# A change to a kernel

A Trainium2 kernel in raw Bass. Each change is traced through the code before it is run; then its result is given, and at the end why.

## The inputs

From the reference program:

~~~python
kernel_name = 'mk_gnn_preln_d4_gnn_r16_1c521f'
~~~

The reference program's inputs, by name, type and shape:

~~~text
x: float32 [3125, 256]
src: int32 [103125]
dst: int32 [103125]
edge_attr_18: float32 [103125, 18]
edge_attr_64: float32 [103125, 64]
edge_type_8: int32 [103125]
edge_weight: float32 [103125]
L0_gnn_Wqkv: float32 [256, 512]
L0_gnn_bqkv: float32 [512]
L0_gnn_Wk_rpe: float32 [18, 128]
L0_gnn_bk_rpe: float32 [128]
L0_gnn_Wq_rpe: float32 [18, 128]
L0_gnn_bq_rpe: float32 [128]
L1_gnn_Wq: float32 [256, 256]
L1_gnn_bq: float32 [256]
L1_gnn_Wk: float32 [256, 256]
L1_gnn_bk: float32 [256]
L1_gnn_Wv: float32 [256, 256]
L1_gnn_bv: float32 [256]
L1_gnn_We: float32 [64, 32]
L1_gnn_be: float32 [32]
L1_gnn_Wo: float32 [256, 256]
L1_gnn_bo: float32 [256]
L1_gnn_ln1_g: float32 [256]
L1_gnn_ln1_b: float32 [256]
L1_gnn_ln2_g: float32 [256]
L1_gnn_ln2_b: float32 [256]
L1_gnn_W1: float32 [256, 1024]
L1_gnn_b1: float32 [1024]
L1_gnn_W2: float32 [1024, 256]
L1_gnn_b2: float32 [256]
L1_gnn_alpha: float32 [1]
L1_gnn_beta: float32 [1]
L2_gnn_weight: float32 [8, 256, 256]
L2_gnn_gamma: float32 [256]
L2_gnn_beta: float32 [256]
L3_gnn_W: float32 [256, 256]
L3_gnn_attn_l: float32 [4, 64]
L3_gnn_attn_r: float32 [4, 64]
L3_gnn_bias: float32 [256]
~~~

## The kernel

This version passes the check below. Parts that the changes do not touch are left out, as marked.

~~~python
from contextlib import ExitStack, contextmanager
import concourse.bass as bass
from concourse import mybir
F32 = mybir.dt.float32
BF16 = mybir.dt.bfloat16
I32 = mybir.dt.int32
ALU = mybir.AluOpType
ACT = mybir.ActivationFunctionType
AX_X = mybir.AxisListType.X
P = 128
N, DIM, E = 3125, 256, 103125
BN = P - 2
NB = -(-N // BN)
# ... lines 14 to 27 left out
TB = -(-T // P)
# ... lines 29 to 32 left out
BIG = 1e30
DEN_EPS = 1e-16
GROUP = 5
MOST_HEADS = 16
GROUPS = NB // GROUP
# ... lines 38 to 55 left out
            def sbuf(name, shape, dt=F32):
                return ctx.enter_context(nc.sbuf_tensor(f"{label}_{name}", shape, dt))
            @staticmethod
            def sem(name):
                s = nc.alloc_semaphore(f"{label}_{name}")
                sems.append(s)
                return s
# ... lines 63 to 68 left out
def bc(ap, n):
    return ap.unsqueeze(len(ap.shape)).to_broadcast([*ap.shape, n])
# ... lines 71 to 81 left out
                def link(ins):
                    n[0] += 1
                    ins.then_inc(pool_step, 1)
                    pool.wait_ge(pool_step, n[0])
# ... lines 86 to 119 left out
    ps = C.psum
# ... lines 121 to 125 left out
    H = projected.shape[1]
    FA = A["edge_attr_64"].shape[1]
    HALF = G // 2
    KV = kv0.shape[1]
# ... lines 130 to 152 left out
        weight = ph.sbuf("weight", [P, TI])
# ... lines 154 to 200 left out
        shift = ph.sbuf("shift", [P, 1])
# ... lines 202 to 213 left out
        weights_in = ph.sem("weights_in")
        dve_step = ph.sem("dve_step")
        made = [0]
        def link(dve, ins):
            made[0] += 1
            ins.then_inc(dve_step, 1)
            dve.wait_ge(dve_step, made[0])
# ... lines 221 to 236 left out
            def _(act):
                fill_blank(act, by_src)
# ... lines 239 to 312 left out
            def _(pool):
                pool.memset(x[96:P], 0.0).then_inc(x_cleared, 1)
                pool.wait_ge(x_cleared, 1)
                pool.memset(x[:, NB - 1, :], 0.0).then_inc(x_cleared, 1)
# ... lines 317 to 344 left out
            def _(sp):
                full = (NB - 1) * BN
                sp.wait_ge(x_cleared, 2)
                sp.dma_start(x[0:BN, 0:NB - 1, :], A["x"][0:full].rearrange("(b p) w -> p b w", p=BN)).then_inc(x_in, 16)
                sp.dma_start(x[0:LAST, NB - 1, :], A["x"][full:N]).then_inc(x_in, 16)
                sp.dma_start(qkv_w[:], A["L0_gnn_Wqkv"].rearrange("(k p) n -> p k n", p=P)).then_inc(weights_in, 16)
                sp.dma_start(qkv_b[:], A["L0_gnn_bqkv"].rearrange("(o n) -> o n", o=1).to_broadcast([P, QW + KV])).then_inc(weights_in, 16)
# ... lines 352 to 568 left out
            def vector(dve, j, b, tail):
                u = b % 2
                if not opening(j, b, 2):
                    dve.wait_ge(next_used, at(j, b)(1, 0) - 1)
                position_ones(dve, keys_of[1], next_hi[:, u], next_lo[:, u], bass.ds(at(j, b)(G, 0), G), next_ready)
# ... lines 574 to 654 left out
            def _(dve):
                lay_out(dve, by_dst, ps[0:NB, TABLE, P:2 * P], 1)
                dve.wait_ge(weights_in, 32)
                dve.wait_ge(x_in, 32)
                dve.tensor_scalar(qkv_b[:, 0:QW], qkv_b[:, 0:QW], QSCALE, None, ALU.mult)
            @block.tensor
            def _(pe):
                lay_out_sums(pe, 1)
# ... lines 663 to 665 left out
        shift_ready = ph.sem("shift_ready")
# ... lines 667 to 788 left out
            def _(pe):
                for i, K in enumerate(keys_of):
                    pe.wait_ge(cont_step, 2 * i + 2)
                    for k in range(TB):
                        last = pe.matmul(ps[:, 2 * i + k // 4, P * (k % 4):P * (k % 4) + P],
                                         K.order.cont_key[:, k:k + 1].to_broadcast([P, P]), C.ident[:], start=True, stop=True)
                    last.then_inc(cont_rows, 1)
class Consts:
    pass
def make_constants(nc, ctx):
    def sb(name, shape, dt=F32):
        return ctx.enter_context(nc.sbuf_tensor(name, shape, dt))
    C = Consts()
    C.psum = ctx.enter_context(nc.psum_tensor("banks", [P, 8, 512], F32))
    C.ident, C.ident_b = sb("ident", [P, P]), sb("ident_b", [P, P], BF16)
    C.lower, C.upper = sb("lower", [P, P]), sb("upper", [P, P])
    C.ones, C.to_next = sb("ones", [P, P]), sb("to_next", [P, P])
    C.zeros_b = sb("zeros_b", [P, P], BF16)
    C.iota, C.iota_i, C.iota_b = sb("iota", [P, P]), sb("iota_i", [P, P], I32), sb("iota_b", [P, P], BF16)
    C.columns, C.minus_p = sb("columns", [P, 2, P]), sb("minus_p", [P, 1])
    C.far_blank = sb("far_blank", [P, DIM + 2 * MOST_HEADS])
    C.far_blanked = nc.alloc_semaphore("far_blanked")
    return C
def make_order(nc, ctx, label, attrs, width, **words):
    def sb(name, shape, dt=F32):
        return ctx.enter_context(nc.sbuf_tensor(f"{label}_{name}", shape, dt))
    O = Order(label, attrs, width, **words)
    O.rec = nc.dram_tensor(f"{label}_records", (EP, width), F32, kind="Internal").ap()
# ... lines 817 to 820 left out
    O.blanked = nc.alloc_semaphore(f"{label}_blanked")
# ... lines 822 to 825 left out
def edge_layer(nc, C, L, label, tab, q, acc, weights):
    kind, H, O, koff = L.kind, L.heads, L.order, L.koff
    MW, OW, ps = L.msg_width, L.out_width, C.psum
# ... lines 829 to 831 left out
    HG = G * H
    dh = DIM // H
    QW = L.q_width
# ... lines 835 to 887 left out
        run_max = ph.sbuf("run_max", [HG, P])
# ... lines 889 to 904 left out
        weights_in = ph.sem("weights_in")
# ... lines 906 to 1180 left out
                def exponentials(j, b):
                    act.wait_ge(below_done, at(j, b)(1, 1))
                    act.activation(expo[:], below[:], ACT.Exp).then_inc(exp_done, 1)
# ... lines 1184 to 1405 left out
def relation_sums(nc, C, O, label, tab, acc):
# ... lines 1407 to 1409 left out
    ps = C.psum
    BUFS = BUFS2
# ... lines 1412 to 1434 left out
        rows = ph.sbuf("rows", [P, BUFS, G, DIM])
# ... lines 1436 to 1515 left out
class Parts:
    def __init__(self, ph, L, far_dram):
        H, OW = L.heads, L.out_width
        self.far_dram = far_dram
        self.conts = ph.sbuf("conts", [P, TB, OW])
        self.same = ph.sbuf("same", [P, TRI, P])
        self.sums = ph.sbuf("sums", [P, TB, OW])
        self.dump_i = ph.sbuf("dump_i", [P, TB], I32)
        self.dump = ph.sbuf("dump", [P, TB])
        self.at_last = ph.sbuf("at_last", [P, TB])
# ... lines 1526 to 1536 stand in the diff
        self.conts_in = ph.sem("conts_in")
        self.max_turned = ph.sem("max_turned")
        self.row_ready = ph.sem("row_ready")
        self.conts_scaled = ph.sem("conts_scaled")
# ... lines 1541 to 1543 left out
        self.conts_ready = ph.sem("conts_ready")
        self.node_step = ph.sem("node_step")
# ... lines 1546 to 1556 stand in the diff
        self.max_row = sbuf("max_row", [H, TB * P])
        self.run_max = sbuf("run_max", [H, TB * P])
        self.factor = sbuf("factor", [P, TB, H])
# ... lines 1560 to 1562 left out
def same_column(k, i):
# ... lines 1564 to 1571 stand in the diff
            last = pe.matmul(C.psum[:, FAR_BANKS[k % len(FAR_BANKS)], 0:L.msg_width], S.same[:, same_column(k, i), :],
                             S.conts[:, i, 0:L.msg_width], start=(i == 0), stop=(i == k))
        last.then_inc(S.conts_summed, 1)
def move_parts(act, C, L, S):
    for k in range(TB):
        act.wait_ge(S.conts_summed, k + 1)
        act.copy(S.sums[:, k, 0:L.msg_width], C.psum[:, FAR_BANKS[k % len(FAR_BANKS)], 0:L.msg_width]).then_inc(S.sums_ready, 1)
def store_parts(pool, C, S):
    pool.wait_ge(C.far_blanked, 16 * len(C.far_tables))
    pool.wait_ge(S.node_step, 3)
    for k in range(TB):
        pool.wait_ge(S.sums_ready, k + 1)
        pool.indirect_dma_start(S.far_dram, bass.IndirectOffsetOnAxis(ap=S.row_i[:, k:k + 1], axis=0), S.sums[:, k, :], None
                                ).then_inc(S.far_out, 16)
def load_parts(sp, S):
    sp.wait_ge(S.far_out, 16 * TB)
# ... lines 1588 to 1594 stand in the diff
                             ).then_inc(S.node_step, 1)
    dve.wait_ge(S.node_step, 1)
    dve.scalar_tensor_tensor(out=S.spare[:], in0=S.of_node[:], scalar=0.0, in1=S.dump[:], op0=ALU.is_equal, op1=ALU.mult
                             ).then_inc(S.node_step, 1)
    dve.wait_ge(S.node_step, 2)
    dve.scalar_tensor_tensor(out=S.row_i[:], in0=S.of_node[:], scalar=-1.0, in1=S.spare[:], op0=ALU.add, op1=ALU.add
                             ).then_inc(S.node_step, 1)
def members(g):
# ... lines 1603 to 1637 stand in the diff
    own, far = home[:, group_of(g), :], S.far[:, group_of(g), :]
    heads = lambda t: t[:, :, 0:DIM].rearrange("p b (h d) -> p b h d", h=H)
    dve.wait_ge(S.conts_scaled, 1 + 2 * g + 2)
    dve.tensor_tensor(heads(own), heads(own), bc(S.dens[:, 0], dh), ALU.mult).then_inc(done, 1)
    dve.tensor_tensor(heads(far), heads(far), bc(S.dens[:, 1], dh), ALU.mult).then_inc(done, 1)
# ... lines 1643 to 1649 stand in the diff
        pass
    @staticmethod
    def gpsimd(pool):
# ... lines 1653 to 1658 stand in the diff
        pass
def split_parts(nc, C, L, ph, S, beside=Alone):
    H, O, MW, OW, ps = L.heads, L.order, L.msg_width, L.out_width, C.psum
    dh = DIM // H
    with ph.block() as block:
        @block.gpsimd
        def _(pool):
            pool.memset(S.conts[:, TB - 1, :], 0.0).then_inc(S.cleared, 1)
# ... lines 1667 to 1675 stand in the diff
            sp.wait_ge(S.cleared, 1)
            sp.dma_start(S.conts[:, 0:TB - 1, 0:OW],
# ... lines 1678 to 1683 stand in the diff
            for k in range(TB):
                last = pe.transpose(ps[0:H, k // 4, P * (k % 4):P * (k % 4) + P], S.conts[:, k, MW:MW + H], C.ident[:])
            last.then_inc(S.max_turned, 1)
            pe.wait_ge(S.row_ready, 1)
# ... lines 1688 to 1698 stand in the diff
            def link(ins):
# ... lines 1700 to 1726 stand in the diff
            link(dve.tensor_tensor(node, node, O.cont_all[:], ALU.mult))
# ... lines 1728 to 1733 stand in the diff
        self.stats = ph.sbuf(f"{name}_stats", [P, NB, 6])
        self.moments = ph.sbuf(f"{name}_moments", [P, NB, 2])
        self.root = ph.sbuf(f"{name}_root", [P, 3, NB])
        self.shift = ph.sbuf(f"{name}_shift", [P, NB])
        self.measured = ph.sem(f"{name}_measured")
        self.root_done = ph.sem(f"{name}_root_done")
        self.shift_ready = ph.sem(f"{name}_shift_ready")
# ... lines 1741 to 1746 left out
        last = dve.bn_aggr(out=M.moments[:, b, :], in_=M.stats[:, b, :])
# ... lines 1748 to 1759 left out
def join_and_project(nc, C, L, label, far_dram, home, x, tables, x_kept, h_kept, ln, weights, key_bias, q_scale, heads):
    ps, O = C.psum, L.order
    KV = 2 * DIM
    TURNED = 2
    KV_BANK, Q_BANK = (4, 6), (5, 7)
    with phase(nc, label) as ph:
        S = Parts(ph, L, far_dram)
# ... lines 1767 to 1770 left out
        weight = ph.sbuf("weight", [P, 2, KV + DIM])
# ... lines 1772 to 1785 stand in the diff
        turned = ph.sem("turned")
# ... lines 1787 to 1792 left out
        class Weights:
# ... lines 1794 to 1803 left out
            def tensor(pe):
                pe.wait_ge(vectors_in, 32)
                pe.wait_ge(weights_in, 112)
                for bank, cols in ((KV_BANK[0], slice(0, KV)), (Q_BANK[0], slice(KV, KV + DIM))):
                    for k in range(2):
                        last = pe.matmul(ps[:, bank, 0:cols.stop - cols.start], offset[:, k:k + 1].to_broadcast([P, P]), weight[:, k, cols],
                                         start=(k == 0), stop=(k == 1))
# ... lines 1811 to 1823 stand in the diff
                dve.tensor_tensor(bias[:, KV:KV + DIM], ps[:, Q_BANK[0], 0:DIM], bias[:, KV:KV + DIM], ALU.add).then_inc(bias_step, 1)
                dve.wait_ge(bias_step, 2)
                keys = bias[:, 0:DIM].rearrange("p (h d) -> p h d", h=heads)
                dve.tensor_tensor(keys, keys, key_more[:].unsqueeze(1).to_broadcast([P, heads, DIM // heads]), ALU.add).then_inc(bias_step, 1)
                dve.tensor_scalar(bias[:, KV:KV + DIM], bias[:, KV:KV + DIM], q_scale, None, ALU.mult).then_inc(bias_step, 1)
        S.split_tiles(L, ph.sbuf)
        split_parts(nc, C, L, ph, S, Weights)
# ... lines 1831 to 1847 stand in the diff
                for u in range(3):
                    sp.wait_ge(stored[u], 16 * len(range(u, NB, 3)))
            @block.tensor
            def _(pe):
# ... lines 1852 to 1858 left out
                def multiply(b):
# ... lines 1860 to 1863 left out
                    for k in range(2):
                        pe.matmul(ps[:, KV_BANK[b % 2], :], hn_t[:, b % 2, k, :], weight[:, k, 0:KV], start=(k == 0), stop=(k == 1))
# ... lines 1866 to 1874 stand in the diff
                    for i in range(GROUP):
# ... lines 1876 to 1879 left out
            def _(act):
                def copy_turned(t, i):
# ... lines 1882 to 1884 left out
                    act.wait_ge(turned, b + 1)
# ... lines 1886 to 1897 stand in the diff
                    if inside:
                        roots(act, M1, g)
                    copy_turned(t, 3)
                    if inside:
                        act.wait_ge(M1.shift_ready, 2 * g + 2)
# ... lines 1903 to 1908 left out
                    if inside:
                        roots(act, M2, g)
                        act.wait_ge(M2.shift_ready, 2 * g + 2)
                        if g >= 2:
                            act.wait_ge(turned, GROUP * (g - 1))
                        for i, b in enumerate(members(g)):
                            act.activation(hn[:, g % 2, i, :], h[:, g % 2, i, :], ACT.Identity, bias=M2.shift[:, b:b + 1],
                                           scale=M2.root[:, 2, b:b + 1]).then_inc(hn_ready, 1)
# ... lines 1917 to 1923 stand in the diff
                    b = GROUP * (t - 1) + i
                    dve.wait_ge(mult_done, b + 1)
# ... lines 1926 to 1953 stand in the diff
                            dve.wait_ge(h_ready, b + 1)
                            measure(dve, M2, b, h[:, g % 2, i, :])
                        variances(dve, M2, g)
                    evacuate(t, 4)
                    if inside:
                        shifts(dve, M2, g)
# ... lines 1960 to 1963 left out
def join_and_forward(nc, C, L, label, far_dram, home, x, rel, x_kept, h_kept, out_w, out_b, alpha_dram, ln, w1, b1, w2, b2, beta_dram, rel_w):
    ps, O = C.psum, L.order
    FB = w1.shape[1] // P
# ... lines 1967 to 1971 left out
    RESULT = (4, 7)
    CHUNK_BANK = (7, 5, 6, 4)
    SLOTS = 6
    with phase(nc, label) as ph:
        S = Parts(ph, L, far_dram)
        M1, M2 = Norm(ph, "affine"), Norm(ph, "relu")
        weight_o, bias_o = ph.sbuf("weight_o", [P, 2, DIM]), ph.sbuf("bias_o", [P, DIM])
        weight1, bias1 = ph.sbuf("weight1", [P, 2, FB * P]), ph.sbuf("bias1", [P, FB])
        weight2, bias2 = ph.sbuf("weight2", [P, FB, DIM]), ph.sbuf("bias2", [P, DIM])
        weight_r = ph.sbuf("weight_r", [P, 2, R * DIM])
        alpha, beta = ph.sbuf("alpha", [P, 1]), ph.sbuf("beta", [P, 1])
        gain, offset = ph.sbuf("gain", [P, 2]), ph.sbuf("offset", [P, 2])
        y = ph.sbuf("y", [P, 2, GROUP, DIM])
        turned_t = ph.sbuf("turned_t", [P, 3, 2, P])
        vectors_in = ph.sem("vectors_in")
        weights_in = ph.sem("weights_in")
        relations_in = ph.sem("relations_in")
        offset_done = ph.sem("offset_done")
        weights_scaled = ph.sem("weights_scaled")
        bias_ready = ph.sem("bias_ready")
# ... lines 1992 to 1997 left out
        bias_added = ph.sem("bias_added")
# ... lines 1999 to 2012 left out
        class Weights(Alone):
            @staticmethod
            def sync(sp):
                with nc.allow_non_contiguous_dma(reason="vectors with an element per row of the weights"):
                    for tile, v in ((gain, ln[0]), (offset, ln[1])):
                        sp.dma_start(tile[:], v.rearrange("(k p) -> p k", p=P)).then_inc(vectors_in, 16)
                    sp.dma_start(bias1[:], b1.rearrange("(f p) -> p f", p=P)).then_inc(vectors_in, 16)
                for tile, v in ((alpha, alpha_dram), (beta, beta_dram)):
                    sp.dma_start(tile[:], v.rearrange("(o n) -> o n", o=1).to_broadcast([P, 1])).then_inc(vectors_in, 16)
                for tile, v in ((bias_o, out_b), (bias2, b2)):
                    sp.dma_start(tile[:], v.rearrange("(o n) -> o n", o=1).to_broadcast([P, DIM])).then_inc(vectors_in, 16)
                for tile, w in ((weight1, w1), (weight_o, out_w), (weight2, w2)):
# ... lines 2025 to 2030 stand in the diff
        yn = ph.sbuf("yn", [P, 3, DIM])
        h2 = ph.sbuf("h2", [P, 3, DIM])
        hidden = ph.sbuf("hidden", [P, 2, FB, P])
        stage = ph.sbuf("stage", [P, SLOTS, CHUNK])
        with ph.block() as block:
            @block.gpsimd
            def _(pool):
                def add_bias(g):
# ... lines 2039 to 2052 stand in the diff
                for k in range(2):
                    pool.tensor_scalar(weight1[:, k, :], weight1[:, k, :], gain[:, k:k + 1], None, ALU.mult).then_inc(weights_scaled, 1)
                pool.wait_ge(x_in, 16)
                for g in range(GROUPS):
                    pool.tensor_tensor(x[:, group_of(g), :], x[:, group_of(g), :], bias2[:].unsqueeze(1).to_broadcast([P, GROUP, DIM]), ALU.add
# ... lines 2058 to 2060 left out
                    pool.tensor_tensor(x[:, group_of(g), :], x[:, group_of(g), :], y[:, g % 2], ALU.add).then_inc(xy_ready, 1)
                    if g + 2 < GROUPS:
# ... lines 2063 to 2069 stand in the diff
                for g in range(GROUPS):
                    if g + 2 < GROUPS:
# ... lines 2072 to 2082 left out
            def _(pe):
# ... lines 2084 to 2132 left out
                def chunks(b, t):
                    pe.wait_ge(turned_copied, t + 1)
                    for c in range(CHUNKS):
                        if count["tables"]:
                            pe.wait_ge(staged, CHUNKS * (b - 1) + c + 1)
                        for k in range(2):
                            last = pe.matmul(ps[:, CHUNK_BANK[c], :], turned_t[:, t % 3, k, :], weight_r[:, k, CHUNK * c:CHUNK * c + CHUNK],
# ... lines 2140 to 2158 stand in the diff
                        banks_free()
                        for b in members(g):
# ... lines 2161 to 2186 left out
            def _(act):
# ... lines 2188 to 2195 left out
                def norm_y(b):
                    act.wait_ge(M1.shift_ready, 2 * (b // GROUP) + 2)
                    act.activation(yn[:, b % 3, :], y[:, b // GROUP % 2, b % GROUP, :], ACT.Identity, bias=M1.shift[:, b:b + 1],
                                   scale=M1.root[:, 2, b:b + 1]).then_inc(yn_ready, 1)
                def gelus(b):
                    if b >= 2:
                        act.wait_ge(forward_done, b - 1)
                    for f in range(FB):
                        if f % FH == 0:
                            act.wait_ge(hidden_mult, 2 * b + f // FH + 1)
                        act.activation(hidden[:, b % 2, f, :], ps[:, HIDDEN + f // FH, P * (f % FH):P * (f % FH) + P], ACT.Gelu,
                                       bias=bias1[:, f:f + 1]).then_inc(hidden_ready, 1)
# ... lines 2208 to 2211 left out
                def evacuate(b):
                    for c in range(CHUNKS):
                        n = CHUNKS * b + c
                        act.wait_ge(chunk_done, n + 1)
# ... lines 2216 to 2227 stand in the diff
                            norm_x(first - GROUP)
                            norm_x(first - GROUP + 1)
                        if g < 3:
                            roots(act, M1, g)
                    elif stage_name == "forward":
# ... lines 2233 to 2249 left out
                    elif stage_name == "tables":
                        copy_turned(chunk_done, CHUNKS * first + CHUNKS)
                        for b in members(g):
# ... lines 2253 to 2256 left out
                            evacuate(b)
                            if b == first and 3 <= g + 1 < GROUPS:
                                roots(act, M1, g + 1)
                            if b == first + 1 and g + 1 < GROUPS:
                                norm_y(GROUP * (g + 1))
# ... lines 2262 to 2277 stand in the diff
                            dve.tensor_tensor(y[:, g % 2, i, :], ps[:, RESULT[b % 2], 0:DIM], y[:, g % 2, i, :], ALU.add).then_inc(y_ready, 1)
                        for i, b in enumerate(members(g)):
# ... lines 2280 to 2292 left out
def batch_norm_and_tables(nc, C, label, agg, x, right, feat, gamma_dram, beta_dram, w_dram, att_l_dram, att_r_dram):
    ps = C.psum
    H = att_l_dram.shape[0]
    DH = DIM // H
    WIDE = DIM + 2 * H
# ... lines 2298 to 2306 left out
        weight = ph.sbuf("weight", [P, 2, WIDE])
# ... lines 2308 to 2312 left out
        shift = ph.sbuf("shift", [P, NB])
# ... lines 2314 to 2318 left out
        weights_in = ph.sem("weights_in")
# ... lines 2320 to 2335 left out
        shift_ready = ph.sem("shift_ready")
# ... lines 2337 to 2345 left out
            def _(pool):
                pool.memset(valid[:], 1.0).then_inc(valid_set, 1)
                pool.wait_ge(valid_set, 1)
                pool.affine_select(out=valid[:], in_=valid[:], compare_op=ALU.is_gt, fill=0.0, base=LAST,
                                   pattern=[[0, 1]], channel_multiplier=-1).then_inc(valid_set, 1)
                for b in range(NB):
                    pool.wait_ge(staged, b + 1)
                    pool.tensor_copy(right[:, b, :], stage[:, b % 3, H + DIM:WIDE]).then_inc(right_kept, 1)
# ... lines 2354 to 2418 left out
                def evacuate(b):
                    act.wait_ge(mult_done, b + 1)
                    if b >= 3:
                        act.wait_ge(stored[b % 3], 16 * (b // 3))
                        act.wait_ge(right_kept, b - 2)
                    act.copy(stage[:, b % 3, :], ps[:, PRODUCT + b % 4, 0:WIDE]).then_inc(staged, 1)
# ... lines 2425 to 2499 left out
def combine(nc, C, L, label, far_dram, home, target, bias_dram, out):
    O = L.order
    with phase(nc, label) as ph:
        S = Parts(ph, L, far_dram)
        bias = ph.sbuf("bias", [P, DIM])
        bias_in = ph.sem("bias_in")
        bias_added = ph.sem("bias_added")
        x_added = ph.sem("x_added")
        stored = ph.sem("stored")
        class Bias(Alone):
            @staticmethod
# ... lines 2511 to 2530 stand in the diff
                    sp.dma_start(out[b0 * BN:(b0 + blocks) * BN].rearrange("(b p) w -> p b w", p=BN), target[0:BN, b0:b0 + blocks, :]
# ... lines 2532 to 2551 stand in the diff
                    dve.tensor_tensor(rows, rows, home[:, group_of(g), 0:DIM], ALU.add).then_inc(x_added, 1)
def build(nc, A, out):
    with ExitStack() as ctx:
        C = make_constants(nc, ctx)
        by_src = make_order(nc, ctx, "by_src", 18, 24, one=18, seg=19, lo=20, idx=21)
        by_dst = make_order(nc, ctx, "by_dst", 32, 40, seg=32, lo=33, idx=34, rel=35, weight=36)
        C.orders = (by_src, by_dst)
        x = ctx.enter_context(nc.sbuf_tensor("x", [P, NB, DIM], F32))
        def table(name, rows, cols):
            return nc.dram_tensor(name, (rows, cols), F32, kind="Internal").ap()
        build_constants(nc, C)
        C.ends = table("ends", TB * P, DIM + 2 * MOST_HEADS)
        C.far_tables = [(heads, table(f"far{i}", FAR_ROWS + TB * P, DIM + 2 * heads))
                        for i, heads in enumerate((16, 8, A["L3_gnn_attn_l"].shape[0]))]
# ... lines 2566 to 2568 left out
        L = Layer(0, H0, by_src, P, P)
        with nc.sbuf_tensor("acc0", [P, NB, L.out_width], F32) as acc:
# ... lines 2571 to 2576 left out
            x_kept, h_kept = (nc.dram_tensor(name, (P, NB, DIM), F32, kind="Internal").ap() for name in ("x1_kept", "h1_kept"))
            join_and_project(nc, C, L, "tables1", far0, acc, x, kv1, x_kept, h_kept, (A["L1_gnn_ln1_g"], A["L1_gnn_ln1_b"]),
                             [(A[f"L1_gnn_W{c}"], A[f"L1_gnn_b{c}"]) for c in "qkv"], A["L1_gnn_be"], (DIM // H1) ** -0.5, H1)
        L = Layer(1, H1, by_dst, DIM, DIM)
        with nc.sbuf_tensor("acc1", [P, NB, L.out_width], F32) as acc:
# ... lines 2582 to 2589 left out
        L = Layer(3, H3, by_dst, H3, H3)
        with nc.sbuf_tensor("right3", [P, NB, H3], F32) as right:
# ... lines 2592 to 2595 left out
            with nc.sbuf_tensor("acc3", [P, NB, L.out_width], F32) as acc:
# ... lines 2597 to 2619 left out
~~~

## The check

Each version is built for the chip and then run in the instruction-level simulator with its race detector on. The run must end, and the outputs must be finite and agree with the reference within bounds. A version can fail by a data race, a semaphore race, a deadlock, NaN or inf, wrong values, a read of memory that it has not written, or a refusal by the build. The simulator fills memory that was never written with NaN and refuses most reads of bytes that still belong to an earlier tile.

## Change 1, to the kernel above

~~~diff
--- before.py
+++ after.py
@@ -1526,11 +1526,10 @@
         self.of_node, self.spare = ph.sbuf("of_node", [P, TB]), ph.sbuf("spare", [P, TB])
         self.row_i = ph.sbuf("row_i", [P, TB], I32)
         self.far = ph.sbuf("far", [P, NB, OW])
-        self.shift = ph.sbuf("shift", [P, 2, GROUP, H])
-        self.most = ph.sbuf("most", [P, GROUP, H])
+        self.shift = ph.sbuf("shift", [P, 2, NB, H])
+        self.most = ph.sbuf("most", [P, NB, H])
         self.dens = ph.sbuf("dens", [P, 2, GROUP, H])
         self.inverse = ph.sbuf("inverse", [P, 2, GROUP, H])
-        self.scale = ph.sbuf("scale", [P, 2, GROUP, H])
         self.cleared = ph.sem("cleared")
         self.far_cleared = ph.sem("far_cleared")
         self.dump_ready = ph.sem("dump_ready")
@@ -1546,11 +1545,10 @@
         self.conts_summed = ph.sem("conts_summed")
         self.sums_ready = ph.sem("sums_ready")
         self.far_out = ph.sem("far_out")
-        self.far_in = [ph.sem(f"far_in{g}") for g in range(GROUPS)]
+        self.far_in = ph.sem("far_in")
         self.shift_ready = ph.sem("shift_ready")
         self.scale_ready = ph.sem("scale_ready")
         self.post_step = ph.sem("post_step")
-        self.joined = ph.sem("joined")
     def split_tiles(self, L, sbuf):
         H = L.heads
         self.cont_pen = sbuf("cont_pen", [H, TB * P + 1])
@@ -1564,8 +1562,8 @@
     return i * TB - i * (i - 1) // 2 + k - i
 def sum_parts(pe, C, L, S):
     pe.wait_ge(S.same_ready, TB)
-    pe.wait_ge(S.conts_ready, 2)
     for k in range(TB):
+        pe.wait_ge(S.conts_ready, k + 2)
         if k >= len(FAR_BANKS):
             pe.wait_ge(S.sums_ready, k + 1 - len(FAR_BANKS))
         for i in range(k + 1):
@@ -1588,7 +1586,7 @@
     sp.wait_ge(S.far_cleared, 1)
     for g in range(GROUPS):
         rows = S.far_dram[GROUP * g * BN:GROUP * (g + 1) * BN, :]
-        sp.dma_start(S.far[0:BN, group_of(g), :], rows.rearrange("(b p) w -> p b w", p=BN)).then_inc(S.far_in[g], 16)
+        sp.dma_start(S.far[0:BN, group_of(g), :], rows.rearrange("(b p) w -> p b w", p=BN)).then_inc(S.far_in, 16)
 def rows_of_parts(dve, S):
     dve.wait_ge(S.dump_ready, 2)
     dve.scalar_tensor_tensor(out=S.of_node[:], in0=S.at_last[:], scalar=BLANK_SEG, in1=S.at_last[:], op0=ALU.is_lt, op1=ALU.mult
@@ -1603,35 +1601,34 @@
     return range(GROUP * g, GROUP * g + GROUP)
 def group_of(g):
     return slice(GROUP * g, GROUP * g + GROUP)
-def group_exponentials(act, S, g):
-    act.wait_ge(S.shift_ready, 2 * g + 2)
-    if g:
-        act.wait_ge(S.joined, g)
-    act.activation(S.scale[:], S.shift[:], ACT.Exp).then_inc(S.scale_ready, 1)
-def group_maxima(dve, L, S, home, g):
+def exponentials(act, S):
+    act.wait_ge(S.shift_ready, 2)
+    act.activation(S.shift[:], S.shift[:], ACT.Exp).then_inc(S.scale_ready, 1)
+def maxima(dve, L, S, home):
     H, MW = L.heads, L.msg_width
-    own, far = home[:, group_of(g), :], S.far[:, group_of(g), :]
-    dve.wait_ge(S.far_in[g], 16)
-    dve.tensor_tensor(S.most[:], far[:, :, MW:MW + H], own[:, :, MW:MW + H], ALU.max).then_inc(S.post_step, 1)
-    dve.wait_ge(S.post_step, 5 * g + 1)
-    dve.tensor_tensor(S.shift[:, 0], own[:, :, MW:MW + H], S.most[:], ALU.subtract).then_inc(S.shift_ready, 1)
-    dve.tensor_tensor(S.shift[:, 1], far[:, :, MW:MW + H], S.most[:], ALU.subtract).then_inc(S.shift_ready, 1)
+    own, far = home[:, :, MW:MW + H], S.far[:, :, MW:MW + H]
+    dve.wait_ge(S.far_in, 16 * GROUPS)
+    dve.tensor_tensor(S.most[:], far, own, ALU.max).then_inc(S.post_step, 1)
+    dve.wait_ge(S.post_step, 1)
+    dve.tensor_tensor(S.shift[:, 0], own, S.most[:], ALU.subtract).then_inc(S.shift_ready, 1)
+    dve.tensor_tensor(S.shift[:, 1], far, S.most[:], ALU.subtract).then_inc(S.shift_ready, 1)
 def group_scales(dve, L, S, home, has_edges, g):
     H, MW = L.heads, L.msg_width
     own, far = home[:, group_of(g), :], S.far[:, group_of(g), :]
-    made = [5 * g + 1]
+    scale, most = S.shift[:, :, group_of(g), :], S.most[:, group_of(g), :]
+    made = [4 * g + 1]
     def link(ins):
         made[0] += 1
         ins.then_inc(S.post_step, 1)
         dve.wait_ge(S.post_step, made[0])
-    dve.wait_ge(S.scale_ready, g + 1)
-    dve.tensor_tensor(S.dens[:, 0], own[:, :, DIM:MW], S.scale[:, 0], ALU.mult)
-    link(dve.tensor_tensor(S.dens[:, 1], far[:, :, DIM:MW], S.scale[:, 1], ALU.mult))
-    link(dve.scalar_tensor_tensor(out=S.most[:], in0=S.dens[:, 0], scalar=DEN_EPS, in1=S.dens[:, 1], op0=ALU.add, op1=ALU.add))
-    link(dve.reciprocal(S.inverse[:, 0], S.most[:]))
+    dve.wait_ge(S.scale_ready, 1)
+    dve.tensor_tensor(S.dens[:, 0], own[:, :, DIM:MW], scale[:, 0], ALU.mult)
+    link(dve.tensor_tensor(S.dens[:, 1], far[:, :, DIM:MW], scale[:, 1], ALU.mult))
+    link(dve.scalar_tensor_tensor(out=most, in0=S.dens[:, 0], scalar=DEN_EPS, in1=S.dens[:, 1], op0=ALU.add, op1=ALU.add))
+    link(dve.reciprocal(S.inverse[:, 0], most))
     link(dve.tensor_tensor(S.inverse[:, 1], S.inverse[:, 0], bc(has_edges[:, group_of(g)], H), ALU.mult))
-    dve.tensor_tensor(S.dens[:, 0], S.scale[:, 0], S.inverse[:, 1], ALU.mult).then_inc(S.conts_scaled, 1)
-    dve.tensor_tensor(S.dens[:, 1], S.scale[:, 1], S.inverse[:, 1], ALU.mult).then_inc(S.conts_scaled, 1)
+    dve.tensor_tensor(S.dens[:, 0], scale[:, 0], S.inverse[:, 1], ALU.mult).then_inc(S.conts_scaled, 1)
+    dve.tensor_tensor(S.dens[:, 1], scale[:, 1], S.inverse[:, 1], ALU.mult).then_inc(S.conts_scaled, 1)
 def group_join(dve, L, S, home, g, done, extra=0):
     H = L.heads
     dh = DIM // H
@@ -1643,7 +1640,6 @@
     dve.wait_ge(done, (3 + extra) * g + 2)
     dve.tensor_tensor(own[:, :, 0:DIM], own[:, :, 0:DIM], far[:, :, 0:DIM], ALU.add).then_inc(done, 1)
     dve.wait_ge(done, (3 + extra) * g + 3)
-    dve.sem_inc(S.joined, 1)
 class Alone:
     @staticmethod
     def sync(sp):
@@ -1653,6 +1649,9 @@
         pass
     @staticmethod
     def tensor(pe):
+        pass
+    @staticmethod
+    def scalar(act):
         pass
     @staticmethod
     def vector(dve):
@@ -1667,9 +1666,7 @@
             pool.iota(S.dump_i[:], pattern=[[P, TB]], base=FAR_ROWS + 1, channel_multiplier=1).then_inc(S.dump_ready, 1)
             pool.wait_ge(S.dump_ready, 1)
             pool.tensor_copy(S.dump[:], S.dump_i[:]).then_inc(S.dump_ready, 1)
-            pool.wait_ge(S.dump_ready, 2)
-            pool.memset(S.far[96:P], 0.0).then_inc(S.far_cleared, 1)
-            pool.wait_ge(S.far_cleared, 1)
+            store_parts(pool, C, S)
             beside.gpsimd(pool)
         @block.sync
         def _(sp):
@@ -1678,6 +1675,7 @@
                          C.ends[0:(TB - 1) * P, 0:OW].rearrange("(b p) w -> p b w", p=P)).then_inc(S.conts_in, 16)
             sp.dma_start(S.conts[0:TLAST, TB - 1, 0:OW], C.ends[(TB - 1) * P:T, 0:OW]).then_inc(S.conts_in, 16)
             beside.sync(sp)
+            load_parts(sp, S)
         @block.tensor
         def _(pe):
             pe.wait_ge(S.conts_in, 32)
@@ -1688,11 +1686,16 @@
             for k in range(TB):
                 last = pe.transpose(ps[:, 2, H * k:H * k + H], S.max_row[:, P * k:P * k + P], C.ident[0:H, 0:H])
             last.then_inc(S.max_turned, 1)
+            sum_parts(pe, C, L, S)
             beside.tensor(pe)
         @block.scalar
         def _(act):
+            act.copy(S.far[96:P].rearrange("p b w -> p (b w)"), C.far_blank[96:P, 0:1].to_broadcast([P - 96, NB * OW])
+                     ).then_inc(S.far_cleared, 1)
             act.wait_ge(S.conts_scaled, 1)
             act.activation(S.factor[:], S.below[:], ACT.Exp).then_inc(S.factor_done, 1)
+            move_parts(act, C, L, S)
+            beside.scalar(act)
         @block.vector
         def _(dve):
             made = [0]
@@ -1700,27 +1703,28 @@
                 made[0] += 1
                 ins.then_inc(S.dve_step, 1)
                 dve.wait_ge(S.dve_step, made[0])
-            link(dve.memset(S.cont_pen[:], -BIG))
+            dve.memset(S.cont_pen[:, 0:1], -BIG)
+            dve.memset(S.cont_pen[:, TB * P:TB * P + 1], -BIG)
             link(dve.tensor_tensor(S.cont_pen[:, 1:TB * P], O.cont_all[0:H, 1:TB * P], O.cont_all[0:H, 0:TB * P - 1], ALU.not_equal))
             link(dve.tensor_scalar(S.cont_pen[:, 1:TB * P], S.cont_pen[:, 1:TB * P], -BIG, None, ALU.mult))
-            dve.wait_ge(S.max_turned, 1)
-            dve.tensor_copy(S.max_row[:, 0:512], ps[0:H, 0, :])
-            link(dve.tensor_copy(S.max_row[:, 512:TB * P], ps[0:H, 1, 0:TB * P - 512]))
-            link(dve.tensor_tensor_scan(S.run_max[:], S.cont_pen[:, 0:TB * P], S.max_row[:], -BIG, ALU.add, ALU.max))
-            dve.tensor_tensor_scan(S.max_row[:, ::-1], S.cont_pen[:, 1:TB * P + 1][:, ::-1], S.run_max[:, ::-1], -BIG,
-                                   ALU.add, ALU.max).then_inc(S.row_ready, 1)
             for i in range(TB):
                 first = same_column(i, i)
                 dve.tensor_scalar(S.same[:, first:first + TB - i, :].rearrange("p k e -> p (k e)"), O.cont_all[:, P * i:TB * P],
                                   O.cont_key[:, i:i + 1], None, ALU.is_equal).then_inc(S.same_ready, 1)
+            dve.wait_ge(S.max_turned, 1)
+            turned_max = ps[0:H, 0:2, :].rearrange("h b e -> h (b e)")[:, 0:TB * P]
+            link(dve.tensor_tensor_scan(S.run_max[:], S.cont_pen[:, 0:TB * P], turned_max, -BIG, ALU.add, ALU.max))
+            dve.tensor_tensor_scan(S.max_row[:, ::-1], S.cont_pen[:, 1:TB * P + 1][:, ::-1], S.run_max[:, ::-1], -BIG,
+                                   ALU.add, ALU.max).then_inc(S.row_ready, 1)
             dve.wait_ge(S.max_turned, 2)
             turned = ps[:, 2, 0:TB * H].rearrange("p (k h) -> p k h", k=TB)
             dve.tensor_tensor(S.below[:], S.conts[:, :, MW:MW + H], turned, ALU.subtract).then_inc(S.conts_scaled, 1)
             dve.tensor_copy(S.sums[:, :, MW:MW + H], turned)
             dve.wait_ge(S.factor_done, 1)
-            v = S.conts[:, :, 0:DIM].rearrange("p k (h d) -> p k h d", h=H)
-            dve.tensor_tensor(v, v, bc(S.factor[:], dh), ALU.mult).then_inc(S.conts_ready, 1)
             dve.tensor_tensor(S.conts[:, :, DIM:MW], S.conts[:, :, DIM:MW], S.factor[:], ALU.mult).then_inc(S.conts_ready, 1)
+            for k in range(TB):
+                v = S.conts[:, k, 0:DIM].rearrange("p (h d) -> p h d", h=H)
+                dve.tensor_tensor(v, v, bc(S.factor[:, k, :], dh), ALU.mult).then_inc(S.conts_ready, 1)
             node = S.node_row[:]
             dve.tensor_tensor(node[:, 0:TB * P - 1], O.cont_all[:, 0:TB * P - 1], O.cont_all[:, 1:TB * P], ALU.not_equal)
             link(dve.memset(node[:, TB * P - 1:TB * P], 1.0))
@@ -1728,6 +1732,7 @@
             by_tile = node.rearrange("p (k e) -> p k e", k=TB)
             link(dve.tensor_tensor(by_tile, by_tile, C.ident[:].unsqueeze(1).to_broadcast([P, TB, P]), ALU.mult))
             link(dve.tensor_reduce(S.at_last[:], by_tile, AX_X, ALU.add))
+            rows_of_parts(dve, S)
             beside.vector(dve)
 class Norm:
     def __init__(self, ph, name):
@@ -1772,14 +1777,16 @@
         bias = ph.sbuf("bias", [P, KV + DIM])
         key_more = ph.sbuf("key_more", [P, DIM // heads])
         gain, offset = ph.sbuf("gain", [P, 2]), ph.sbuf("offset", [P, 2])
+        gain_q = ph.sbuf("gain_q", [P, 2])
         stage = ph.sbuf("stage", [P, 3, KV])
         weights_in = ph.sem("weights_in")
         vectors_in = ph.sem("vectors_in")
         offset_done = ph.sem("offset_done")
         weights_scaled = ph.sem("weights_scaled")
+        gain_ready = ph.sem("gain_ready")
         bias_step = ph.sem("bias_step")
         x_added = ph.sem("x_added")
-        x_stored = ph.sem("x_stored")
+        x_stored = [ph.sem(f"x_stored{u}") for u in range(2)]
         h_ready = ph.sem("h_ready")
         h_stored = ph.sem("h_stored")
         hn_ready = ph.sem("hn_ready")
@@ -1811,13 +1818,19 @@
                 last.then_inc(offset_done, 1)
             @staticmethod
             def gpsimd(pool):
-                pool.wait_ge(offset_done, 1)
+                pass
+            @staticmethod
+            def scalar(act):
+                act.wait_ge(offset_done, 1)
+                act.wait_ge(gain_ready, 1)
                 for k in range(2):
-                    pool.tensor_scalar(weight[:, k, 0:KV], weight[:, k, 0:KV], gain[:, k:k + 1], None, ALU.mult).then_inc(weights_scaled, 1)
-                    pool.tensor_scalar(weight[:, k, KV:KV + DIM], weight[:, k, KV:KV + DIM], gain[:, k:k + 1], q_scale, ALU.mult, ALU.mult
+                    for cols, factor in ((slice(0, KV), gain), (slice(KV, KV + DIM), gain_q)):
+                        act.activation(weight[:, k, cols], weight[:, k, cols], ACT.Identity, bias=C.far_blank[:, 0:1], scale=factor[:, k:k + 1]
                                        ).then_inc(weights_scaled, 1)
             @staticmethod
             def vector(dve):
+                dve.wait_ge(vectors_in, 32)
+                dve.tensor_scalar(gain_q[:], gain[:], q_scale, None, ALU.mult).then_inc(gain_ready, 1)
                 dve.wait_ge(weights_in, 112)
                 dve.wait_ge(offset_done, 1)
                 dve.tensor_tensor(bias[:, 0:KV], ps[:, KV_BANK[0], :], bias[:, 0:KV], ALU.add).then_inc(bias_step, 1)
@@ -1831,17 +1844,16 @@
         with ph.block() as block:
             @block.gpsimd
             def _(pool):
-                store_parts(pool, C, S)
                 for g in range(GROUPS):
                     pool.wait_ge(x_added, 4 * g + 4)
-                    pool.dma_start(x_kept[:, group_of(g), :], x[:, group_of(g), :]).then_inc(x_stored, 16)
+                    pool.dma_start(x_kept[:, group_of(g), :], x[:, group_of(g), :]).then_inc(x_stored[g % 2], 16)
                     pool.wait_ge(h_ready, GROUP * g + GROUP)
                     pool.dma_start(h_kept[:, group_of(g), :], h[:, g % 2]).then_inc(h_stored, 16)
-                pool.wait_ge(x_stored, 16 * GROUPS)
+                for u in range(2):
+                    pool.wait_ge(x_stored[u], 16 * len(range(u, GROUPS, 2)))
                 pool.wait_ge(h_stored, 16 * GROUPS)
             @block.sync
             def _(sp):
-                load_parts(sp, S)
                 for b in range(NB):
                     sp.wait_ge(staged, b + 1)
                     sp.dma_start(tables[b * BN:b * BN + BN, :], stage[0:BN, b % 3, :]).then_inc(stored[b % 3], 16)
@@ -1866,9 +1878,9 @@
                     for k in range(2):
                         last = pe.matmul(ps[:, Q_BANK[b % 2], 0:DIM], hn_t[:, b % 2, k, :], weight[:, k, KV:KV + DIM], start=(k == 0), stop=(k == 1))
                     last.then_inc(mult_done, 1)
-                sum_parts(pe, C, L, S)
                 pe.wait_ge(weights_scaled, 4)
                 pe.wait_ge(S.sums_ready, TB)
+                pe.wait_ge(bias_step, 2)
                 for g in range(GROUPS):
                     b0 = GROUP * g
                     turn(b0)
@@ -1886,12 +1898,10 @@
                     if b >= 2:
                         act.wait_ge(mult_done, b - 1)
                     act.copy(hn_t[:, b % 2], ps[:, TURNED + b % 2, 0:2 * P].rearrange("p (k e) -> p k e", k=2)).then_inc(turned_copied, 1)
-                move_parts(act, C, L, S)
+                exponentials(act, S)
                 for t in range(GROUPS + 1):
                     g = t
                     inside = g < GROUPS
-                    if inside:
-                        group_exponentials(act, S, g)
                     copy_turned(t, 0)
                     copy_turned(t, 1)
                     copy_turned(t, 2)
@@ -1917,7 +1927,7 @@
             @block.vector
             def _(dve):
                 dve.wait_ge(bias_step, 4)
-                rows_of_parts(dve, S)
+                maxima(dve, L, S, home)
                 def evacuate(t, i):
                     if t < 1:
                         return
@@ -1926,28 +1936,26 @@
                     if b >= 3:
                         dve.wait_ge(stored[b % 3], 16 * (b // 3))
                     dve.tensor_tensor(stage[:, b % 3, :], ps[:, KV_BANK[b % 2], :], bias[:, 0:KV], ALU.add).then_inc(staged, 1)
-                    dve.wait_ge(x_stored, 16 * (b // GROUP) + 16)
+                    dve.wait_ge(x_stored[b // GROUP % 2], 16 * (b // GROUP // 2) + 16)
                     dve.tensor_tensor(x[:, b, :], ps[:, Q_BANK[b % 2], 0:DIM], bias[:, KV:KV + DIM], ALU.add).then_inc(q_kept, 1)
                 for t in range(GROUPS + 1):
                     g = t
                     inside = g < GROUPS
                     if inside:
-                        group_maxima(dve, L, S, home, g)
                         group_scales(dve, L, S, home, O.has_edges, g)
-                    evacuate(t, 0)
-                    if inside:
                         group_join(dve, L, S, home, g, x_added, 1)
                         rows = x[:, group_of(g), :]
                         dve.tensor_tensor(rows, rows, home[:, group_of(g), 0:DIM], ALU.add).then_inc(x_added, 1)
-                    evacuate(t, 1)
+                    evacuate(t, 0)
                     if inside:
                         dve.wait_ge(x_added, 4 * g + 4)
                         for b in members(g):
                             measure(dve, M1, b, x[:, b, :])
                         variances(dve, M1, g)
-                    evacuate(t, 2)
+                    evacuate(t, 1)
                     if inside:
                         shifts(dve, M1, g)
+                    evacuate(t, 2)
                     evacuate(t, 3)
                     if inside:
                         for i, b in enumerate(members(g)):
@@ -2025,6 +2033,26 @@
                     sp.dma_start(tile[:], w.rearrange("(k p) n -> p k n", p=P)).then_inc(weights_in, 16)
                 load_h(sp, 0)
                 load_h(sp, 1)
+            @staticmethod
+            def gpsimd(pool):
+                pool.wait_ge(vectors_in, 112)
+                pool.wait_ge(weights_in, 48)
+                pool.tensor_scalar(weight_o[:], weight_o[:], alpha[:], None, ALU.mult).then_inc(weights_scaled, 1)
+                pool.tensor_scalar(bias_o[:], bias_o[:], alpha[:], None, ALU.mult).then_inc(weights_scaled, 1)
+                pool.tensor_scalar(bias2[:], bias2[:], beta[:], None, ALU.mult).then_inc(weights_scaled, 1)
+            @staticmethod
+            def tensor(pe):
+                pe.wait_ge(vectors_in, 112)
+                pe.wait_ge(weights_in, 48)
+                for f in range(FB):
+                    for k in range(2):
+                        last = pe.matmul(ps[:, RESULT[0], f:f + 1], weight1[:, k, f * P:f * P + P], offset[:, k:k + 1],
+                                         start=(k == 0), stop=(k == 1))
+                last.then_inc(offset_done, 1)
+            @staticmethod
+            def vector(dve):
+                dve.wait_ge(offset_done, 1)
+                dve.tensor_tensor(bias1[:], ps[:, RESULT[0], 0:FB], bias1[:], ALU.add).then_inc(bias_ready, 1)
         with ExitStack() as split:
             S.split_tiles(L, lambda name, shape: split.enter_context(nc.sbuf_tensor(f"{label}_{name}", shape, F32)))
             split_parts(nc, C, L, ph, S, Weights)
@@ -2039,14 +2067,8 @@
                     pool.wait_ge(h_in[g % 2], 16 * (g // 2) + 16)
                     pool.tensor_tensor(y[:, g % 2], y[:, g % 2], bias_o[:].unsqueeze(1).to_broadcast([P, GROUP, DIM]), ALU.add
                                        ).then_inc(bias_added, 1)
-                pool.wait_ge(vectors_in, 112)
-                pool.wait_ge(weights_in, 48)
-                pool.tensor_scalar(weight_o[:], weight_o[:], alpha[:], None, ALU.mult).then_inc(weights_scaled, 1)
-                pool.tensor_scalar(bias_o[:], bias_o[:], alpha[:], None, ALU.mult).then_inc(weights_scaled, 1)
-                pool.tensor_scalar(bias2[:], bias2[:], beta[:], None, ALU.mult).then_inc(weights_scaled, 1)
                 pool.wait_ge(weights_scaled, 3)
                 add_bias(0)
-                store_parts(pool, C, S)
                 add_bias(1)
                 pool.tensor_scalar(weight2[:], weight2[:], beta[:], None, ALU.mult).then_inc(weights_scaled, 1)
                 pool.wait_ge(offset_done, 1)
@@ -2063,7 +2085,6 @@
                         add_bias(g + 2)
             @block.sync
             def _(sp):
-                load_parts(sp, S)
                 sp.dma_start(x[:], x_kept).then_inc(x_in, 16)
                 for r in range(R):
                     sp.dma_start(weight_r[:, :, r * DIM:r * DIM + DIM], rel_w[r].rearrange("(k p) n -> p k n", p=P)).then_inc(relations_in, 16)
@@ -2140,19 +2161,11 @@
                                              start=(k == 0), stop=(k == 1))
                         last.then_inc(chunk_done, 1)
                     count["tables"] += 1
-                sum_parts(pe, C, L, S)
                 for stage_name, g in stages_of_forward():
                     first, last_block = GROUP * g, GROUP * g + GROUP - 1
                     if stage_name == "out":
                         if g == 0:
                             pe.wait_ge(S.sums_ready, TB)
-                            pe.wait_ge(vectors_in, 112)
-                            pe.wait_ge(weights_in, 48)
-                            for f in range(FB):
-                                for k in range(2):
-                                    last = pe.matmul(ps[:, RESULT[0], f:f + 1], weight1[:, k, f * P:f * P + P], offset[:, k:k + 1],
-                                                     start=(k == 0), stop=(k == 1))
-                            last.then_inc(offset_done, 1)
                             pe.wait_ge(bias_ready, 1)
                             pe.wait_ge(weights_scaled, 3)
                         t = turn_out(first)
@@ -2216,12 +2229,10 @@
                         if n >= SLOTS:
                             act.wait_ge(stored[n % SLOTS], 16 * (n // SLOTS))
                         act.copy(stage[:, n % SLOTS, :], ps[:, CHUNK_BANK[c], :]).then_inc(staged, 1)
-                move_parts(act, C, L, S)
+                exponentials(act, S)
                 for stage_name, g in stages_of_forward():
                     first, last_block = GROUP * g, GROUP * g + GROUP - 1
-                    if stage_name == "join":
-                        group_exponentials(act, S, g)
-                    elif stage_name == "out":
+                    if stage_name == "out":
                         for b in members(g):
                             copy_turned(out_done, b + 1)
                         if g:
@@ -2262,16 +2273,12 @@
                                 norm_y(GROUP * (g + 1) + 1)
             @block.vector
             def _(dve):
-                rows_of_parts(dve, S)
+                maxima(dve, L, S, home)
                 for stage_name, g in stages_of_forward():
                     if stage_name == "join":
-                        group_maxima(dve, L, S, home, g)
                         group_scales(dve, L, S, home, O.has_edges, g)
                         group_join(dve, L, S, home, g, joined_rows)
                     elif stage_name == "out":
-                        if g == 0:
-                            dve.wait_ge(offset_done, 1)
-                            dve.tensor_tensor(bias1[:], ps[:, RESULT[0], 0:FB], bias1[:], ALU.add).then_inc(bias_ready, 1)
                         dve.wait_ge(bias_added, g + 1)
                         for i, b in enumerate(members(g)):
                             dve.wait_ge(out_done, b + 1)
@@ -2511,20 +2518,16 @@
             def sync(sp):
                 sp.dma_start(bias[:], bias_dram.rearrange("(o n) -> o n", o=1).to_broadcast([P, DIM])).then_inc(bias_in, 16)
             @staticmethod
-            def gpsimd(pool):
-                pool.wait_ge(bias_in, 16)
+            def vector(dve):
+                dve.wait_ge(bias_in, 16)
                 for g in range(GROUPS):
                     group = target[:, group_of(g), :]
-                    pool.tensor_tensor(group, group, bias[:].unsqueeze(1).to_broadcast([P, GROUP, DIM]), ALU.add).then_inc(bias_added, 1)
+                    dve.tensor_tensor(group, group, bias[:].unsqueeze(1).to_broadcast([P, GROUP, DIM]), ALU.add).then_inc(bias_added, 1)
         S.split_tiles(L, ph.sbuf)
         split_parts(nc, C, L, ph, S, Bias)
         with ph.block() as block:
-            @block.gpsimd
-            def _(pool):
-                store_parts(pool, C, S)
             @block.sync
             def _(sp):
-                load_parts(sp, S)
                 for g in range(GROUPS):
                     b0, blocks = g * GROUP, GROUP - (g == GROUPS - 1)
                     sp.wait_ge(x_added, 4 * g + 4)
@@ -2532,20 +2535,14 @@
                                  ).then_inc(stored, 16)
                 sp.dma_start(out[(NB - 1) * BN:N], target[0:LAST, NB - 1, :]).then_inc(stored, 16)
                 sp.wait_ge(stored, 16 * (GROUPS + 1))
-            @block.tensor
-            def _(pe):
-                sum_parts(pe, C, L, S)
             @block.scalar
             def _(act):
-                move_parts(act, C, L, S)
-                for g in range(GROUPS):
-                    group_exponentials(act, S, g)
+                exponentials(act, S)
             @block.vector
             def _(dve):
-                rows_of_parts(dve, S)
+                maxima(dve, L, S, home)
                 dve.wait_ge(bias_added, GROUPS)
                 for g in range(GROUPS):
-                    group_maxima(dve, L, S, home, g)
                     group_scales(dve, L, S, home, O.has_edges, g)
                     group_join(dve, L, S, home, g, x_added, 1)
                     rows = target[:, group_of(g), :]
~~~

### Trace

1. Hunks in order.
 - Parts: `shift` and `most` grow to NB columns, `scale` goes, `far_in` becomes one semaphore, `joined` goes.
 - `sum_parts`: waits `conts_ready` k+2 per tile.
 - `load_parts`: all loads count on `far_in`.
 - `group_exponentials`/`group_maxima` become whole-range `exponentials`/`maxima`; `group_scales` slices them, with `made = [4 * g + 1]`.
 - `group_join`: `sem_inc(S.joined)` goes. `Alone` gains `scalar`.
 - `split_parts`: store, load, sum, move and row steps move in; ScalarE clears `far[96:P]`; the first scan reads PSUM banks 0 and 1; message scaling goes tile by tile.
 - join_and_project: `gain_q`, `gain_ready`, two `x_stored`; weight scaling moves to ScalarE; a `bias_step` wait is added; evacuations shift.
 - join_and_forward: scaling, offset product and `bias1` add move to the first block; exponentials and maxima go in front.
 - combine: bias add moves to VectorE; Pool and PE bodies leave block two.

2. Sizes: NB = ceil(3125/126) = 25, GROUPS = 5. The old copy of columns 512 to TB*P through bank 1 puts TB from 5 to 8. Growth at H = 16: `shift` 160 to 800 floats, `most` 80 to 400, `scale` -160, so +800 floats = 3200 bytes per partition, plus 8 for `gain_q`. At H = 8 it is 1600 bytes. The tile lists are partly left out, so no total can be formed; the `ExitStack` around `split_tiles` in join_and_forward shows space matters there. This stays a small open risk.

3. `conts_ready`: VectorE adds 1 after the `DIM:MW` product, then 1 per tile. k=0 waits 2: denominators and tile 0. k=3 waits 5: tiles 0 to 3. The last waits TB+1, the total. The matmul reads `S.conts[:, i, 0:L.msg_width]` with i <= k, so every operand is final. `bc(S.factor[:, k, :], dh)` gives [P,H,dh], matching v. Closed.

4. Does the scan see unwritten `cont_pen`? Columns 0 and TB*P have their own memsets; the linked not_equal writes 1 to TB*P-1. The memsets carry no increment, but the linked instruction behind them on VectorE's strict FIFO does, and the following `dve.wait_ge` completes before the scan. All TB*P+1 columns are covered.
 The scan's in1 is `ps[0:H, 0:2, :]` merged to 1024 columns and cut to TB*P. Banks are adjacent 2 KiB pieces of a partition, the operand is fp32, and in0 is in SBUF. The Trainium skill's PSUM page allows one VectorE tensor input from PSUM, so it is legal. The producer is the transposes ending in `max_turned` 1, which is waited. `max_row` is written whole by the reversed scan and `run_max` by the first.

5. PSUM in block one. Could `sum_parts` overwrite banks 0 to 2 while VectorE reads them? PE waits `row_ready`, after the scan of banks 0 and 1. The reads of bank 2 (`below`, then the copy to `sums`) precede the `conts_ready` increments on VectorE, which PE awaits. Closed.
 Could the following `beside.tensor` overwrite a bank that `move_parts` still reads? It writes `KV_BANK[0]` = 4 and `Q_BANK[0]` = 5, or `RESULT[0]` = 4, with no `sums_ready` wait for TB in front. Before the change, the forward offset product stood behind `pe.wait_ge(S.sums_ready, TB)`. FAR_BANKS is left out. If it holds 4 or 5, ScalarE reads and PE writes meet unordered, a bank conflict. If not, nothing meets. The printed lines do not settle it.

6. Waiting cycles in block one. VectorE: scans, `below`, wait `factor_done`, scaling, `at_last`, `rows_of_parts`, beside. ScalarE: far clear, wait `conts_scaled` 1, factor, `move_parts` behind PE's sums, beside. PE: transposes, sums, beside. Pool: memset, iota, `store_parts` behind `node_step` 3 and `sums_ready`. SP: conts, weights, then `load_parts` behind `far_out` and `far_cleared`. In project, ScalarE's beside waits `offset_done` (PE) and `gain_ready` (VectorE, which waits only `vectors_in` 32 first). Each edge points to earlier work; no cycle.

7. Stored rows: `S.sums[:, k, :]` takes 0:MW from ScalarE (`sums_ready`) and MW on from the VectorE copy, ahead of the third `node_step` that Pool awaits. `dump` is ready at `dump_ready` 2, and `at_last` is linked. SP waits 16*TB on `far_out`, the full total, before reading the far table. The moved order holds.

8. Far clear: partitions 96 to 127, NB*OW = 7200 elements at H = 16, legal for ScalarE; the source broadcasts `C.far_blank[96:P, 0:1]`. SP overwrites 96 to 125 only after `far_cleared`. That column 0 holds zero is set in `build_constants`, which is left out; the name and its use to blank message columns fit zero. The same column is the zero bias of the weight scaling.

9. `far_in`: five loads of 16; `maxima` waits 80, which only the full total meets. `post_step`: `maxima` gives 1, each group links 4. g=0 ends at 5, g=2 starts from 9 and ends at 13, g=4 ends at 21. `conts_scaled` is 1+2g+2: 3, 7, 11, agreeing with two increments per group after the first 1. `shift_ready` 2 then `scale_ready` 1 order the in-place Exp on both sides. `group_scales` reuses `most` after both subtracts, because `scale_ready` follows them. With `scale` gone, no ScalarE write needs `joined`.

10. `x_stored`: at t=1 group 0 waits [0] >= 16; at t=2 group 1 waits [1] >= 16; at t=3 group 2 waits [0] >= 32; at t=5 group 4 waits [0] >= 48. Could group 2's store help meet the 16 on [0]? It needs `x_added` 12, made at t=2 after all evacuations of t=1. No. The final waits of 48 and 32 match three and two stores.

11. Evacuation order: VectorE now reaches `shifts` before `evacuate(t, 2)`. ScalarE's `roots` follows copies 0 to 2. Copy 2 waits turned b0+3 and mult_done b0+1. Product b0 uses the bank pair of b0-2 and b0+1 that of b0-1, both evacuated at t-1. Even product b0+2 needs only b0, evacuated before `measure`. No cycle in the printed waits; the bodies of `turn` and `multiply` are partly left out.

12. Project weights: ScalarE scales after `offset_done`, which implies weights loaded and read by PE; `gain_ready` follows `vectors_in` 32. Four increments meet PE's wait of 4. `gain * q_scale` keeps the same product.

13. Forward: 7 vector loads give 112 and 3 weight loads 48. Pool's three scalings meet `weights_scaled` 3; `weight1` is scaled in block two behind `offset_done`; `bias_ready` still gates PE. Combine: five bias adds, then `bias_added` 5 is waited; `target` and `bias` are both in SBUF, and `bias_in` is waited.

14. Weighing: every printed count and order closes. The riskiest new access is the offset product in banks 4 and 5 beside ScalarE's copies out of FAR_BANKS (step 5): a possible race on unseen values, not a shown one. Next is the space growth of step 2. Closest to a fault among settled items, the PSUM scan closes by `dve.wait_ge(S.max_turned, 1)`. The forecast is a pass, with a bank race as the main alternative.

Verdict before the run: it passes the check (chance of passing: 73 in 100).

### Result

The version passed the check. It also gave the right result on a Trainium2 chip.

## Why change 1 passed

A near version failed with a semaphore race:

~~~text
SemaphoreRace: Pool (I-16402) increments semaphore 135:tables1_x_stored from 16 to 32 and is not ordered after DVE (I-17000)'s wait for it >= 16, which can be met by Pool (I-16398) (incremented it to 16) and also by this update: on hardware the wait may pass after either.
~~~

From that version to this one:

~~~diff
--- before.py
+++ after.py
@@ -1787,5 +1787,5 @@
         bias_step = ph.sem("bias_step")
         x_added = ph.sem("x_added")
-        x_stored = ph.sem("x_stored")
+        x_stored = [ph.sem(f"x_stored{u}") for u in range(2)]
         h_ready = ph.sem("h_ready")
         h_stored = ph.sem("h_stored")
@@ -1847,8 +1847,9 @@
                 for g in range(GROUPS):
                     pool.wait_ge(x_added, 4 * g + 4)
-                    pool.dma_start(x_kept[:, group_of(g), :], x[:, group_of(g), :]).then_inc(x_stored, 16)
+                    pool.dma_start(x_kept[:, group_of(g), :], x[:, group_of(g), :]).then_inc(x_stored[g % 2], 16)
                     pool.wait_ge(h_ready, GROUP * g + GROUP)
                     pool.dma_start(h_kept[:, group_of(g), :], h[:, g % 2]).then_inc(h_stored, 16)
-                pool.wait_ge(x_stored, 16 * GROUPS)
+                for u in range(2):
+                    pool.wait_ge(x_stored[u], 16 * len(range(u, GROUPS, 2)))
                 pool.wait_ge(h_stored, 16 * GROUPS)
             @block.sync
@@ -1936,5 +1937,5 @@
                         dve.wait_ge(stored[b % 3], 16 * (b // 3))
                     dve.tensor_tensor(stage[:, b % 3, :], ps[:, KV_BANK[b % 2], :], bias[:, 0:KV], ALU.add).then_inc(staged, 1)
-                    dve.wait_ge(x_stored, 16 * (b // GROUP) + 16)
+                    dve.wait_ge(x_stored[b // GROUP % 2], 16 * (b // GROUP // 2) + 16)
                     dve.tensor_tensor(x[:, b, :], ps[:, Q_BANK[b % 2], 0:DIM], bias[:, KV:KV + DIM], ALU.add).then_inc(q_kept, 1)
                 for t in range(GROUPS + 1):
~~~

The riskiest point is the reordered VectorE loop in join_and_project. `group_join` and the residual add of group t now come before `evacuate(t, 0)`. At t=1 they bring `x_added` to 8, which releases Pool's store of group 1 before VectorE reaches its first wait for group 0's store.

In the near version both stores add 16 to one `x_stored`. The message shows it: the update "from 16 to 32" is not ordered after the wait for >= 16, and either increment can meet that wait. Pool (I-16398) is likely group 0's store and Pool (I-16402) group 1's. The wait protects rows of `x` that the store still reads before Q overwrites them.

`then_inc(x_stored[g % 2], 16)` keeps it right. Group 0's wait uses `x_stored[0]`, whose next increment is group 2's. That store needs `x_added` 12, made at t=2, after every evacuation of t=1 on VectorE.

In the kernel before the change one semaphore sufficed because `evacuate(t, 0)` stood in front of `group_join`, so its wait came before group 1's store could be issued.

The rule comes from the message. The Trainium skill's DMA page agrees: two DMAs in flight on one semaphore can fill the count early.

The trace in hindsight. The forecast was right. Step 10 decided it: it asks whether group 2's store could meet the 16 on `x_stored[0]` and closes that by `x_added` 12 coming at t=2. It does not say why two semaphores became necessary, namely the join moved ahead of `evacuate(t, 0)`.



Step 5 rested on the left-out FAR_BANKS, step 2 on left-out tile lists, step 8 on a guess that `C.far_blank` holds zero, and step 11 partly on left-out bodies. The pass settles the space doubt and the doubt about the blank, and shows no bank conflict in step 5. The final weighing put step 5's banks first and left out the `x_stored` order, the sharper risk.

To carry over. When a reorder lets the next store be released before the wait for the previous store on the same semaphore, check which later increment could also meet that wait; alternating semaphores are enough if the store after next is ordered behind the wait or behind the increments that the wait counted.
